# A change to a kernel

A Trainium2 kernel in Tile for eight cores. Each change is traced through the code before it is run; then its result is given, and at the end why.

## The inputs

From the reference program:

~~~python
kernel_name = 'mk_vit_tower_d1_tok_img256_r4_7624f6'
~~~

The reference program's inputs, by name, type and shape, before any split over the cores:

~~~text
x: bfloat16 [4, 64, 64, 64]
L0_tok_conv1_w: bfloat16 [16, 64]
L0_tok_conv1_b: bfloat16 [16]
L0_tok_bn_gamma: bfloat16 [16]
L0_tok_bn_beta: bfloat16 [16]
L0_tok_bn_mean: bfloat16 [16]
L0_tok_bn_var: bfloat16 [16]
L0_tok_conv2_w: bfloat16 [9, 16]
L0_tok_conv2_b: bfloat16 [9]
L0_attn_Wq: bfloat16 [64, 64]
L0_attn_bq: bfloat16 [64]
L0_attn_Wk: bfloat16 [64, 64]
L0_attn_bk: bfloat16 [64]
L0_attn_Wv: bfloat16 [64, 64]
L0_attn_bv: bfloat16 [64]
L0_attn_Wo: bfloat16 [64, 64]
L0_attn_bo: bfloat16 [64]
L0_ffn_gate_w: bfloat16 [64, 8]
L0_ffn_gate_b: bfloat16 [8]
L0_ffn_w1: bfloat16 [8, 64, 256]
L0_ffn_b1: bfloat16 [8, 256]
L0_ffn_w2: bfloat16 [8, 256, 64]
L0_ffn_b2: bfloat16 [8, 64]
~~~

## The kernel

This version passes the check below.

~~~python
import numpy as np
import ml_dtypes
import concourse.bass as bass
import concourse.tile as tile
from concourse import mybir
from concourse.libnrt import PhysicalAddress, logical_to_physical_core_id
from concourse.replica_groups import get_dma_mask_from_physical
F32 = mybir.dt.float32
BF = mybir.dt.bfloat16
AF = mybir.ActivationFunctionType
OP = mybir.AluOpType
AX = mybir.AxisListType
ET = mybir.EngineType
G = [list(range(8))]
BIG = 1.0e30
CAP = 2560
def input_shard_spec():
    return {"x": (("core_a", "core_b"), None, None, None)}
def _route(arm, r):
    me = arm.logical
    p = logical_to_physical_core_id(me - me % 8 + r, arm.node_id_4)
    q = PhysicalAddress.from_phys(p)
    return q.pnc, q.rid, get_dma_mask_from_physical(int(arm) % 128, p)
def _mask_between(arm, src, dst):
    base = arm.logical - arm.logical % 8
    a = logical_to_physical_core_id(base + src, arm.node_id_4)
    b = logical_to_physical_core_id(base + dst, arm.node_id_4)
    return get_dma_mask_from_physical(a, b)
def _consts():
    p = np.arange(128)
    ident = np.eye(128, dtype=np.float32)
    key = (p % 32) * 4 + p // 32
    lt = (key[:, None] < key[None, :]).astype(np.float32)
    bdiag = (p[:, None] // 32 == p[None, :] // 32).astype(np.float32)
    tie = np.zeros((128, 128), np.float32)
    tie[:, 0:8] = 8 - np.arange(8)[None, :]
    tie[0:8, 8:16] = np.eye(8)
    tie[0:8, 16:24] = -BIG * (1 - np.eye(8))
    tie[0, 32] = 1.0
    return np.concatenate([ident, lt, bdiag, tie], axis=1).astype(ml_dtypes.bfloat16)
def kernel(tc, ins, outs):
    nc = tc.nc
    V, S, T, P = nc.vector, nc.scalar, nc.tensor, nc.gpsimd
    mm = T.matmul
    out = outs[0]
    cst_d = nc.inline_tensor(_consts(), name="cst_d")
    before = (np.arange(8)[None, :] < np.arange(8)[:, None]).astype(np.float32)
    bef_d = nc.inline_tensor(before.astype(ml_dtypes.bfloat16), name="bef_d")
    with (
        tc.sbuf_pool(name="sb", bufs=1) as sb,
        tc.sbuf_pool(name="wk", bufs=2) as wk,
        tc.psum_pool(name="ps", bufs=1) as ps,
    ):
        def t(shape, dt, name):
            return sb.tile(shape, dt, name=name)
        def psS():
            return ps.tile([128, 1024], F32, name="Sx", tag="S", bufs=2)
        def psH(shape=(128, 512), dt=F32):
            return ps.tile(list(shape), dt, name="Hx", tag="H", bufs=2)
        UY = [ps.tile([128, 512], F32, name=f"UY{h}") for h in range(2)]
        pid = nc.sync.partition_id()
        xin = ins["x"]
        xc = t([64, 4, 2, 512], BF, "xc")
        xcv = xin[0].rearrange("c (q g r) w -> c q g (r w)", q=4, g=2)
        xo = t([128, 18, 64], BF, "xo")
        V.memset(xo[0:32, 0:1, :], 0.0)
        V.memset(xo[96:128, 17:18, :], 0.0)
        chan = bass.ds((pid % 2) * 32, 32)
        w1row = t([16, 64], BF, "w1row")
        prow = t([1, 5, 16], BF, "prow")
        c2in = t([9, 17], BF, "c2in")
        cst = t([128, 512], BF, "cst")
        S.dma_start(out=cst[:], in_=cst_d[:, :])
        P.dma_start(out=w1row[:], in_=ins["L0_tok_conv1_w"][:, :])
        for k, nm in enumerate(("conv1_b", "bn_gamma", "bn_beta", "bn_mean", "bn_var")):
            P.dma_start(out=prow[:, k, :], in_=ins["L0_tok_" + nm][:].unsqueeze(0))
        nc.sync.dma_start(out=xc[:, :, 0, :], in_=xcv[:, :, 0, :])
        S.dma_start(out=xc[:, :, 1, :], in_=xcv[:, :, 1, :])
        for q in range(4):
            lo, hi = q * 16 - 1, q * 16 + 17
            a, b = max(lo, 0), min(hi, 64)
            nc.sync.dma_start(
                out=xo[q * 32:q * 32 + 32, a - lo:a - lo + b - a, :],
                in_=xin[0, chan, a:b, :])
        P.dma_start(out=c2in[:, 0:16], in_=ins["L0_tok_conv2_w"][:, :])
        P.dma_start(out=c2in[:, 16:17], in_=ins["L0_tok_conv2_b"][:].unsqueeze(1))
        ident = cst[:, 0:128]
        lt = cst[:, 128:256]
        bdiag = cst[:, 256:384]
        tie = cst[:, 384:392]
        def col(v):
            return v[:].unsqueeze(1)
        wqkv = t([64, 3, 64], BF, "wqkv")
        bqkv = t([64, 3, 1], BF, "bqkv")
        for k, nm in enumerate("qkv"):
            S.dma_start(out=wqkv[:, k, :], in_=ins["L0_attn_W" + nm][:, :])
            P.dma_start(out=bqkv[:, k, :], in_=col(ins["L0_attn_b" + nm]))
        wo = t([64, 64], BF, "wo")
        S.dma_start(out=wo[:], in_=ins["L0_attn_Wo"][:, :])
        bo_bc = t([128, 64], BF, "bo_bc")
        P.dma_start(out=bo_bc[:], in_=ins["L0_attn_bo"][:].unsqueeze(0).to_broadcast([128, 64]))
        gw = t([64, 8], BF, "gw")
        P.dma_start(out=gw[:], in_=ins["L0_ffn_gate_w"][:, :])
        gb_bc = t([128, 8], BF, "gb_bc")
        P.dma_start(out=gb_bc[:], in_=ins["L0_ffn_gate_b"][:].unsqueeze(0).to_broadcast([128, 8]))
        w1 = t([128, 8, 256], BF, "w1")
        for h in range(2):
            nc.sync.dma_start(out=w1[64 * h:64 * h + 64], in_=ins["L0_ffn_w1"][:, :, :].rearrange("e d f -> d e f"))
        b1r = t([8, 256], BF, "b1r")
        P.dma_start(out=b1r[:], in_=ins["L0_ffn_b1"][:, :])
        w2 = t([128, 8, 2, 64], BF, "w2")
        for c in range(2):
            S.dma_start(out=w2[:, :, c, :], in_=ins["L0_ffn_w2"][:, c * 128:c * 128 + 128, :].rearrange("e f d -> f e d"))
        b2p = t([64, 64], BF, "b2p")
        P.memset(b2p[:], 0.0)
        P.dma_start(out=b2p[0:8, :], in_=ins["L0_ffn_b2"][:, :])
        bef = t([128, 8], BF, "bef")
        nc.sync.dma_start(out=bef[:], in_=bef_d[bass.ds(pid, 1), :].to_broadcast([128, 8]))
        eps = t([128, 1], F32, "eps")
        V.memset(eps[:], 1e-5)
        one1 = t([1, 1], F32, "one1")
        V.memset(one1[:], 1.0)
        Yt = t([128, 16, 66], BF, "Yt")
        P.memset(Yt[:], 0.0)
        ones = t([128, 128], BF, "ones")
        P.memset(ones[:], 1.0)
        ptr = psH((128, 1024), BF)
        T.transpose(ptr[0:64, 0:16], w1row[:], ident[0:16, 0:16])
        w1T = t([64, 32], BF, "w1T")
        V.memset(w1T[:], 0.0)
        V.tensor_copy(w1T[:, 0:16], ptr[0:64, 0:16])
        pf = t([1, 5, 16], F32, "pf")
        V.tensor_copy(pf[:], prow[:])
        srow = t([1, 16], F32, "srow")
        half = t([1, 16], F32, "half")
        V.memset(half[:], -0.5)
        V.tensor_scalar(srow[:], pf[:, 4, :], 1e-5, None, op0=OP.add)
        P.tensor_tensor(srow[:], srow[:], half[:], op=OP.pow)
        V.tensor_mul(srow[:], srow[:], pf[:, 1, :])
        brow = t([1, 16], F32, "brow")
        V.tensor_sub(brow[:], pf[:, 0, :], pf[:, 3, :])
        V.tensor_mul(brow[:], brow[:], srow[:])
        V.tensor_add(brow[:], brow[:], pf[:, 2, :])
        exprow = t([1, 2, 4, 32], F32, "exprow")
        V.memset(exprow[:], 0.0)
        V.memset(exprow[:, 1, :, 16:17], 1.0)
        V.tensor_copy(exprow[:, 0, :, 0:16], srow[:].unsqueeze(1).to_broadcast([1, 4, 16]))
        V.tensor_copy(exprow[:, 1, :, 0:16], brow[:].unsqueeze(1).to_broadcast([1, 4, 16]))
        psb = psH()
        for k in range(2):
            mm(psb[:, k:k + 1], exprow[:, k, :, :].rearrange("a q o -> a (q o)"), one1[:], start=True, stop=True)
        sbias = t([128, 2], F32, "sbias")
        V.tensor_copy(sbias[:], psb[:, 0:2])
        c2x = t([9, 4, 32], BF, "c2x")
        V.memset(c2x[:], 0.0)
        V.tensor_copy(c2x[:, :, 0:17], c2in[:].unsqueeze(1).to_broadcast([9, 4, 17]))
        pc2 = psH()
        mm(pc2[:, 0:9], c2x[:].rearrange("k q o -> k (q o)"), ident[0:9, 0:9], start=True, stop=True)
        c2s = t([128, 9], F32, "c2s")
        V.tensor_copy(c2s[:], pc2[:, 0:9])
        stat = t([128, 9, 128], BF, "stat")
        V.tensor_tensor(stat[:], c2s[:].unsqueeze(2).to_broadcast([128, 9, 128]),
                        bdiag.unsqueeze(1).to_broadcast([128, 9, 128]), op=OP.mult)
        pconv = psS()
        for g in range(2):
            for q in range(4):
                mm(pconv[q * 32:q * 32 + 32, g * 512:g * 512 + 512], w1T[:], xc[:, q, g, :],
                   start=True, stop=True, tile_position=(0, q * 32))
            S.activation(Yt[:, g * 8:g * 8 + 8, 1:65],
                         pconv[:, g * 512:g * 512 + 512].rearrange("p (r w) -> p r w", w=64),
                         AF.Relu, bias=sbias[:, 1:2], scale=sbias[:, 0:1])
        hps = [UY[0], UY[1]]
        for g in range(4):
            for i in range(3):
                wd = psS()
                for j in range(3):
                    mm(wd[:, j * 256:j * 256 + 256], stat[:, i * 3 + j, :],
                       Yt[:, 4 * g:4 * g + 4, 2 - j:66 - j], start=True, stop=True)
                pr = wk.tile([128, 3, 4, 64], BF, name="pr")
                V.tensor_tensor(pr[:].rearrange("p j r w -> p j (r w)"),
                                xo[:, i + 4 * g:i + 4 * g + 4, :].rearrange("p r w -> p (r w)").unsqueeze(1).to_broadcast([128, 3, 256]),
                                wd[:, 0:768].rearrange("p (j f) -> p j f", j=3), op=OP.mult)
                ho = hps[g // 2][:, (g % 2) * 256:(g % 2) * 256 + 256].rearrange("p (r w) -> p r w", w=64)
                mm(ho, ident, pr[:, 1, :, :], start=(i == 0), stop=False, skip_group_check=True)
                mm(ho[:, :, 1:64], ident, pr[:, 0, :, 0:63], start=False, stop=False, skip_group_check=True)
                mm(ho[:, :, 0:63], ident, pr[:, 2, :, 1:64], start=False, stop=(i == 2), skip_group_check=True)
        h0b = t([128, 16, 64], F32, "h0b")
        xx = t([128, 2, 1024], BF, "xx")
        xk = xx[:, 0, :].rearrange("p (t w) -> p t w", w=64)
        xT = xx[:, 1, :].rearrange("p (u k) -> p u k", k=128)
        V.memset(xk[:, :, 63:64], 1.0)
        def norm_stats(srcs, n, nm, on_act):
            st = wk.tile([128, n, 6], F32, name="st" + nm)
            for k in range(n):
                V.bn_stats(st[:, k, :], srcs(k))
            mean = wk.tile([128, n], F32, name="mean" + nm)
            var = wk.tile([128, n], F32, name="var" + nm)
            d = wk.tile([128, n], F32, name="d" + nm)
            V.tensor_add(mean[:], st[:, :, 1], st[:, :, 4])
            V.tensor_sub(d[:], st[:, :, 1], st[:, :, 4])
            V.tensor_add(var[:], st[:, :, 2], st[:, :, 5])
            V.tensor_mul(d[:], d[:], d[:])
            V.tensor_scalar(d[:], d[:], 0.25, 1e-5, op0=OP.mult, op1=OP.add)
            V.scalar_tensor_tensor(var[:], var[:], 1.0 / 64.0, d[:], op0=OP.mult, op1=OP.add)
            rstd = wk.tile([128, n], F32, name="rstd" + nm)
            P.tensor_tensor(rstd[:], var[:], nhalf[:, 0:n], op=OP.pow)
            nmr = wk.tile([128, n], F32, name="nmr" + nm)
            V.scalar_tensor_tensor(nmr[:], mean[:], -0.5, rstd[:], op0=OP.mult, op1=OP.mult)
            return rstd, nmr
        nhalf = t([128, 16], F32, "nhalf")
        V.memset(nhalf[:], -0.5)
        hv = [hps[k][:].rearrange("p (t w) -> p t w", w=64) for k in range(2)]
        rstd, nmr = norm_stats(lambda k: hps[k // 8][:, (k % 8) * 64:(k % 8) * 64 + 64], 16, "a", True)
        for k in range(16):
            V.tensor_scalar(xk[:, k, 0:63], hv[k // 8][:, k % 8, 0:63], rstd[:, k:k + 1], nmr[:, k:k + 1],
                            op0=OP.mult, op1=OP.add)
        for k in range(2):
            V.tensor_tensor(h0b[:, 8 * k:8 * k + 8, :], hv[k], bo_bc[:].unsqueeze(1).to_broadcast([128, 8, 64]), op=OP.add)
        ptx = psH((128, 1024), BF)
        for u in range(8):
            T.transpose(ptx[:, u * 128:u * 128 + 128], xx[:, 0, u * 128:u * 128 + 128], ident)
        V.tensor_copy(xx[:, 1, :], ptx[:])
        xx2 = t([128, 2, 1024], BF, "xx2")
        with tc.collective(replica_groups=G, shared_outs=[xx2[:]], sems=1, stream="x") as cc:
            for arm in tc.SwitchCoreId([ET.Pool]):
                pnc, rid, msk = _route(arm, arm.logical % 8 ^ 1)
                cc.remote_dma(xx2[:], xx[:], remote_sem=cc.sems[0], pid=pnc, routing_id=rid, dma_engine_mask=msk)
            cc.wait_inc(cc.sems[0], bin(msk).count("1"), acquire=[xx2[:]])
        xkt = [xx[:, 0, :].rearrange("p (t w) -> p t w", w=64), xx2[:, 0, :].rearrange("p (t w) -> p t w", w=64)]
        xTt = [xx[:, 1, :].rearrange("p (u k) -> p u k", k=128), xx2[:, 1, :].rearrange("p (u k) -> p u k", k=128)]
        wf = t([64, 3, 64], F32, "wf")
        wl = t([64, 3], F32, "wl")
        V.tensor_copy(wl[:], wqkv[:, :, 63])
        for k in range(3):
            V.tensor_scalar(wf[:, k, :], wqkv[:, k, :], wl[:, k:k + 1], None, op0=OP.subtract)
        V.tensor_copy(wf[:, 0, 63:64], bqkv[:, 0, :])
        V.tensor_copy(wf[:, 2, 63:64], bqkv[:, 2, :])
        wkm = t([64, 64], F32, "wkm")
        V.tensor_copy(wkm[:], wf[:, 1, :])
        V.tensor_copy(wkm[:, 63:64], bqkv[:, 1, :])
        V.memset(wf[:, 1, 63:64], 0.0)
        wqd = t([64, 2, 64], F32, "wqd")
        V.tensor_copy(wqd[:], wf[:, 0, :].unsqueeze(1).to_broadcast([64, 2, 64]))
        wkd = t([64, 2, 64], F32, "wkd")
        V.tensor_copy(wkd[:], wf[:, 1, :].unsqueeze(1).to_broadcast([64, 2, 64]))
        wvd = t([64, 2, 64], F32, "wvd")
        V.tensor_copy(wvd[:], wf[:, 2, :].unsqueeze(1).to_broadcast([64, 2, 64]))
        wkmd = t([64, 2, 64], F32, "wkmd")
        V.tensor_copy(wkmd[:], wkm[:].unsqueeze(1).to_broadcast([64, 2, 64]))
        e0 = t([64, 1], F32, "e0")
        V.tensor_copy(e0[:], cst[0:64, 416:417])
        pwo = psH((128, 1024), BF)
        T.transpose(pwo[0:64, 0:64], wo[:], ident[0:64, 0:64])
        woT = t([64, 64], F32, "woT")
        V.tensor_copy(woT[:], pwo[0:64, 0:64])
        pw = psH()
        fl = lambda a: a[:].rearrange("d a w -> d (a w)")
        mm(pw[:, 0:128], fl(wqd), fl(wkd), start=True, stop=True)
        mm(pw[:, 128:192], fl(wvd), woT[:], start=True, stop=True)
        mm(pw[:, 192:193], fl(wqd), e0[:], start=True, stop=True)
        mm(pw[:, 193:194], fl(wkmd), e0[:], start=True, stop=True)
        aT = t([128, 128], BF, "aT")
        V.tensor_scalar(aT[:], pw[:, 0:128], 0.125, None, op0=OP.mult)
        wov = t([128, 64], BF, "wov")
        V.tensor_copy(wov[:], pw[:, 128:192])
        mq = t([128, 2], BF, "mq")
        V.tensor_copy(mq[:], pw[:, 192:194])
        gwd = t([64, 8], BF, "gwd")
        V.tensor_copy(gwd[:], gw[:])
        mst = t([128, 8, 256], BF, "mst")
        P.memset(mst[:], 0.0)
        dn = t([8, 16], F32, "dn")
        V.tensor_copy(dn[:], cst[0:8, 392:408])
        b1m = t([8, 8, 256], BF, "b1m")
        for e in range(8):
            P.tensor_scalar(b1m[:, e, :], b1r[:], dn[:, e:e + 1], dn[:, 8 + e:9 + e], op0=OP.mult, op1=OP.add)
        for h in range(2):
            P.tensor_copy(mst[64 * h:64 * h + 8], b1m[:])
        qT = t([128, 16, 128], BF, "qT")
        qTv = qT[:].rearrange("p (u h) k -> p h u k", h=2)
        for n in range(2):
            for h in range(2):
                pq = psH()
                mm(pq[:], aT[64 * h:64 * h + 64, :], xT[64 * h:64 * h + 64, 4 * n:4 * n + 4, :], start=True, stop=True)
                V.tensor_copy(qTv[:, h, 4 * n:4 * n + 4, :], pq[:].rearrange("p (u k) -> p u k", k=128))
        pm = [psH(), psH()]
        for k in range(16):
            h = k % 2
            mm(pm[h][:, (k // 2) * 2:(k // 2) * 2 + 2], xT[64 * h:64 * h + 64, k // 2, :], mq[64 * h:64 * h + 64, :], start=True, stop=True)
        msk2 = t([128, 16, 2], F32, "msk2")
        for h in range(2):
            V.tensor_scalar(msk2[:].rearrange("p (u h) c -> p h u c", h=2)[:, h],
                            pm[h][:, 0:16].rearrange("p (u c) -> p u c", c=2), 0.0, None, op0=OP.not_equal)
        rmask = t([128, 16], F32, "rmask")
        V.tensor_mul(rmask[:], msk2[:, :, 0], msk2[:, :, 1])
        h1 = t([128, 16, 64], F32, "h1")
        ysc = t([128, 16, 64], F32, "ysc")
        oneh = t([128, 16, 8], BF, "oneh")
        prb = t([128, 16], F32, "prb")
        ohp = [t([128, 4, 2, 64], BF, f"ohp{k}") for k in range(2)]
        for o in ohp:
            P.memset(o[:], 0.0)
        def attention(b):
            tiles = slice(4 * b, 4 * b + 4)
            steps = []
            for s in range(2):
                for u in range(0, 8, 2):
                    for h in range(2):
                        steps.append((s, h, (u, u + 1)))
            for n, (s, h, us) in enumerate(steps):
                st = psS()
                for k, u in enumerate(us):
                    mm(st[:, k * 512:k * 512 + 512], xTt[s][64 * h:64 * h + 64, u, :],
                       qT[64 * h:64 * h + 64, tiles, :], start=True, stop=True)
                pt = wk.tile([128, 1024], BF, name="pt", bufs=4)
                S.activation(pt[:], st[:], AF.Exp)
                for k, u in enumerate(us):
                    for q in range(4):
                        for r in range(2):
                            mm(UY[r][:, q * 64:q * 64 + 64],
                               pt[64 * r:64 * r + 64, k * 512 + q * 128:k * 512 + q * 128 + 128],
                               xkt[s][64 * r:64 * r + 64, 2 * u + h, :],
                               start=(n == 0 and k == 0 and q == 0), stop=(n == 15 and k == 1), skip_group_check=True)
        def ffn(b):
            tl = slice(4 * b, 4 * b + 4)
            u = wk.tile([128, 4, 64], F32, name="u")
            V.tensor_copy(u[:].rearrange("p t w -> p (t w)"), UY[0][:, 0:256])
            V.tensor_tensor(u[:].rearrange("p t w -> p (t w)"), u[:].rearrange("p t w -> p (t w)"), UY[1][:, 0:256], op=OP.add)
            rz = wk.tile([128, 4], F32, name="rz")
            V.reciprocal(rz[:], u[:, :, 63])
            V.tensor_mul(rz[:], rz[:], rmask[:, tl])
            un = wk.tile([128, 4, 64], BF, name="un")
            V.tensor_tensor(un[:], u[:], rz[:].unsqueeze(2).to_broadcast([128, 4, 64]), op=OP.mult)
            pt = psH((128, 1024), BF)
            for k in range(2):
                T.transpose(pt[:, k * 128:k * 128 + 128], un[:, 2 * k:2 * k + 2, :].rearrange("p t w -> p (t w)"), ident)
            unT = wk.tile([128, 2, 128], BF, name="unT")
            V.tensor_copy(unT[:].rearrange("p a k -> p (a k)"), pt[:, 0:256])
            pa = [psH(), psH()]
            for k in range(4):
                h = k % 2
                mm(pa[h][:, (k // 2) * 64:(k // 2) * 64 + 64], unT[64 * h:64 * h + 64, k // 2, :], wov[64 * h:64 * h + 64, :], start=True, stop=True)
            for h in range(2):
                sel = lambda a: a[:, 4 * b:4 * b + 4, :].rearrange("p (u h) w -> p h u w", h=2)[:, h]
                V.tensor_tensor(sel(h1), pa[h][:, 0:128].rearrange("p (u w) -> p u w", w=64), sel(h0b), op=OP.add)
            rstd, nmr = norm_stats(lambda k: h1[:, 4 * b + k, :], 4, "b", False)
            x2 = wk.tile([128, 4, 2, 64], BF, name="x2")
            for k in range(4):
                V.tensor_scalar(x2[:, k], h1[:, 4 * b + k, :].unsqueeze(1).to_broadcast([128, 2, 64]),
                                rstd[:, k:k + 1], nmr[:, k:k + 1], op0=OP.mult, op1=OP.add)
            pt = psH((128, 1024), BF)
            for k in range(4):
                T.transpose(pt[:, k * 128:k * 128 + 128], x2[:, k].rearrange("p a w -> p (a w)"), ident)
            x2T = wk.tile([128, 512], BF, name="x2T")
            V.tensor_copy(x2T[:], pt[:, 0:512])
            pg = psH()
            for k in range(4):
                mm(pg[:, k * 8:k * 8 + 8], x2T[0:64, k * 128:k * 128 + 128], gwd[:], start=True, stop=True)
            lg = wk.tile([128, 4, 8], F32, name="lg")
            V.tensor_tensor(lg[:], pg[:, 0:32].rearrange("p (t e) -> p t e", e=8), gb_bc[:].unsqueeze(1).to_broadcast([128, 4, 8]), op=OP.add)
            mx = wk.tile([128, 4], F32, name="mx")
            V.tensor_reduce(mx[:], lg[:], axis=AX.X, op=OP.max)
            lm = wk.tile([128, 4, 8], F32, name="lm")
            V.tensor_tensor(lm[:], lg[:], mx[:].unsqueeze(2).to_broadcast([128, 4, 8]), op=OP.subtract)
            ex = wk.tile([128, 4, 8], F32, name="ex")
            S.activation(ex[:], lm[:], AF.Exp)
            eq = wk.tile([128, 4, 8], F32, name="eq")
            V.scalar_tensor_tensor(eq[:], lm[:], 0.0, tie.unsqueeze(1).to_broadcast([128, 4, 8]), op0=OP.is_equal, op1=OP.mult)
            V.tensor_reduce(mx[:], eq[:], axis=AX.X, op=OP.max)
            V.tensor_tensor(oneh[:, tl, :], eq[:], mx[:].unsqueeze(2).to_broadcast([128, 4, 8]), op=OP.is_equal)
            op_ = ohp[b % 2]
            V.tensor_copy(op_[:, :, :, 0:8], oneh[:, tl, :].unsqueeze(2).to_broadcast([128, 4, 2, 8]))
            sm = wk.tile([128, 4], F32, name="sm")
            V.tensor_reduce(sm[:], ex[:], axis=AX.X, op=OP.add)
            V.reciprocal(prb[:, tl], sm[:])
            pt = psH((128, 1024), BF)
            for k in range(4):
                T.transpose(pt[:, k * 128:k * 128 + 128], op_[:, k].rearrange("p a w -> p (a w)"), ident)
            ohT = wk.tile([128, 512], BF, name="ohT")
            V.tensor_copy(ohT[:], pt[:, 0:512])
            hm = wk.tile([128, 16, 512], BF, name="hm")
            for j in range(16):
                e, c, h = j // 2, j % 2, j % 2
                hs = slice(64 * h, 64 * h + 64)
                ph = psH()
                mm(ph[:], w1[hs, e, c * 128:c * 128 + 128], x2T[hs, :], start=True, stop=False)
                mm(ph[:], mst[hs, e, c * 128:c * 128 + 128], ohT[hs, :], start=False, stop=True)
                V.tensor_scalar(hm[:, j, :], ph[:], 0.0, None, op0=OP.max)
            py = [psH(), psH()]
            for q in range(4):
                for j in range(16):
                    for r in range(2):
                        mm(py[r][:, q * 64:q * 64 + 64], hm[64 * r:64 * r + 64, j, q * 128:q * 128 + 128],
                           w2[64 * r:64 * r + 64, j // 2, j % 2, :], start=(j == 0), stop=(j == 15 and r == 1), skip_group_check=True)
                mm(py[0][:, q * 64:q * 64 + 64], ohT[0:64, q * 128:q * 128 + 128], b2p[:], start=False, stop=True, skip_group_check=True)
            y = wk.tile([128, 4, 64], F32, name="y")
            V.tensor_copy(y[:].rearrange("p t w -> p (t w)"), py[0][:, 0:256])
            V.tensor_tensor(y[:].rearrange("p t w -> p (t w)"), y[:].rearrange("p t w -> p (t w)"), py[1][:, 0:256], op=OP.add)
            V.tensor_tensor(ysc[:, tl, :], y[:], prb[:, tl].unsqueeze(2).to_broadcast([128, 4, 64]), op=OP.mult)
        for b in range(4):
            attention(b)
            ffn(b)
        cum = t([128, 16, 8], F32, "cum")
        V.tensor_copy(cum[:, 0, :], oneh[:, 0, :])
        for k in range(1, 16):
            V.tensor_tensor(cum[:, k, :], cum[:, k - 1, :], oneh[:, k, :], op=OP.add)
        cnt = t([128, 8], BF, "cnt")
        V.tensor_copy(cnt[:], cum[:, 15, :])
        allc = t([128, 8, 8], BF, "allc")
        with tc.collective(replica_groups=G, shared_outs=[allc[:]], sems=1, stream="y") as cc:
            inc = cc.remote_dma_broadcast_einops(allc[:], cnt[:], remote_sem=cc.sems[0], repeat="R p f -> S p R f")
            cc.wait_inc(cc.sems[0], inc, acquire=[allc[:]])
        offs = t([128, 8, 8], BF, "offs")
        V.tensor_tensor(offs[:], allc[:], bef[:].unsqueeze(2).to_broadcast([128, 8, 8]), op=OP.mult)
        pp = psH()
        mm(pp[:, 0:8], lt, cnt[:], start=True, stop=False)
        for r in range(8):
            mm(pp[:, 0:8], ones[:], offs[:, r, :], start=False, stop=(r == 7))
        tot = t([128, 16, 8], F32, "tot")
        V.tensor_tensor(tot[:], cum[:], pp[:, 0:8].unsqueeze(1).to_broadcast([128, 16, 8]), op=OP.add)
        kp = t([128, 16, 8], F32, "kp")
        V.scalar_tensor_tensor(kp[:], tot[:], float(CAP), oneh[:], op0=OP.is_le, op1=OP.mult)
        gate = t([128, 16], F32, "gate")
        V.tensor_reduce(gate[:], kp[:], axis=AX.X, op=OP.add)
        ob = t([128, 16, 64], BF, "ob")
        for k in range(16):
            V.scalar_tensor_tensor(ob[:, k, :], ysc[:, k, :], gate[:, k:k + 1], h1[:, k, :], op0=OP.mult, op1=OP.add)
        every = t([128, 8, 1024], BF, "every")
        obf = ob[:].rearrange("p t w -> p (t w)")
        with tc.collective(replica_groups=G, shared_outs=[every[:]], sems=1, stream="z") as cc:
            for arm in tc.SwitchCoreId([ET.Pool]):
                r = arm.logical % 8
                if r:
                    pnc, rid, msk = _route(arm, 0)
                    cc.remote_dma(every[:, r, :], obf, remote_sem=cc.sems[0], pid=pnc, routing_id=rid, dma_engine_mask=msk)
                else:
                    cc.wait_entry_barrier(synchronizes=[every[:]])
                    P.tensor_copy(every[:, 0, :], obf)
                    cc.wait_inc(cc.sems[0], sum(bin(_mask_between(arm, k, 0)).count("1") for k in range(1, 8)), acquire=[every[:]])
        ov = out.rearrange("b (h c q r) w -> b h q c (r w)", h=2, c=32, q=4)
        ev = every[:].rearrange("p (b h) f -> p b h f", h=2)
        with tc.If(nc.partition_id() == 0):
            for b in range(4):
                for h in range(2):
                    for q in range(4):
                        eng = nc.sync if q % 2 else nc.scalar
                        eng.dma_start(out=ov[b, h, q], in_=ev[q * 32:q * 32 + 32, b, h, :])
~~~

## The check

Each version is built for the chip and then run in the instruction-level simulator with its race detector on. The run must end, and the outputs must be finite and agree with the reference within bounds. A version can fail by a data race, a semaphore race, a deadlock, NaN or inf, wrong values, a read of memory that it has not written, or a refusal by the build. The simulator fills memory that was never written with NaN and refuses most reads of bytes that still belong to an earlier tile. Tile gives a tile its slot at its first write; tiles of one tag take their slots in the order in which the code first writes them, while other ready work may be reordered; a deadlock over slots is found when the kernel is built. The race detector takes semaphore waits and drains, with what follows from them, as order. Queue order serves between TensorE's matmuls and transposes, except in the row-tile case below; on another engine it does not order a compute instruction's write after an earlier compute instruction's read, whatever the distance. It also counts as data races, when nothing orders them, two engines on one PSUM bank and 32-partition quadrant, reads included; two matmuls from different row tiles of one tiling mode into one bank and quadrant; and two Pool instructions in which different Q7 cores both read or both write the same 16 partitions, the cores being counted from each operand's start partition. A wait on an engine's compute instruction covers its earlier compute instructions. Most reads of SBUF or PSUM bytes last written under another tensor's name are refused, padding included.

## Change 1, to the kernel above

~~~diff
--- before.py
+++ after.py
@@ -57,7 +57,7 @@
             return ps.tile([128, 1024], F32, name="Sx", tag="S", bufs=2)
         def psH(shape=(128, 512), dt=F32):
             return ps.tile(list(shape), dt, name="Hx", tag="H", bufs=2)
-        UY = [ps.tile([128, 512], F32, name=f"UY{h}") for h in range(2)]
+        UY = ps.tile([128, 1024], F32, name="UY")
         pid = nc.sync.partition_id()
         xin = ins["x"]
         xc = t([64, 4, 2, 512], BF, "xc")
@@ -169,7 +169,7 @@
             S.activation(Yt[:, g * 8:g * 8 + 8, 1:65],
                          pconv[:, g * 512:g * 512 + 512].rearrange("p (r w) -> p r w", w=64),
                          AF.Relu, bias=sbias[:, 1:2], scale=sbias[:, 0:1])
-        hps = [UY[0], UY[1]]
+        hps = [UY[:, 0:512], UY[:, 512:1024]]
         for g in range(4):
             for i in range(3):
                 wd = psS()
@@ -209,7 +209,7 @@
             return rstd, nmr
         nhalf = t([128, 16], F32, "nhalf")
         V.memset(nhalf[:], -0.5)
-        hv = [hps[k][:].rearrange("p (t w) -> p t w", w=64) for k in range(2)]
+        hv = [hps[k].rearrange("p (t w) -> p t w", w=64) for k in range(2)]
         rstd, nmr = norm_stats(lambda k: hps[k // 8][:, (k % 8) * 64:(k % 8) * 64 + 64], 16, "a", True)
         for k in range(16):
             V.tensor_scalar(xk[:, k, 0:63], hv[k // 8][:, k % 8, 0:63], rstd[:, k:k + 1], nmr[:, k:k + 1],
@@ -261,8 +261,10 @@
         mm(pw[:, 193:194], fl(wkmd), e0[:], start=True, stop=True)
         aT = t([128, 128], BF, "aT")
         V.tensor_scalar(aT[:], pw[:, 0:128], 0.125, None, op0=OP.mult)
-        wov = t([128, 64], BF, "wov")
-        V.tensor_copy(wov[:], pw[:, 128:192])
+        wov = t([128, 65], BF, "wov")
+        V.tensor_copy(wov[:, 0:64], pw[:, 128:192])
+        V.tensor_copy(wov[0:64, 64:65], cst[0:64, 63:64])
+        V.tensor_copy(wov[64:128, 64:65], cst[64:128, 127:128])
         mq = t([128, 2], BF, "mq")
         V.tensor_copy(mq[:], pw[:, 192:194])
         gwd = t([64, 8], BF, "gwd")
@@ -296,110 +298,281 @@
         h1 = t([128, 16, 64], F32, "h1")
         ysc = t([128, 16, 64], F32, "ysc")
         oneh = t([128, 16, 8], BF, "oneh")
-        prb = t([128, 16], F32, "prb")
-        ohp = [t([128, 4, 2, 64], BF, f"ohp{k}") for k in range(2)]
-        for o in ohp:
-            P.memset(o[:], 0.0)
-        def attention(b):
-            tiles = slice(4 * b, 4 * b + 4)
-            steps = []
+        lm = t([128, 16, 8], F32, "lm")
+        ohp = t([128, 16, 2, 64], BF, "ohp")
+        P.memset(ohp[:], 0.0)
+        blocks = [(0, 2), (2, 4), (6, 4), (10, 4), (14, 2)]
+        steps = []
+        for b, (t0, nt) in enumerate(blocks):
+            kt = 8 // nt
+            grp = []
             for s in range(2):
-                for u in range(0, 8, 2):
-                    for h in range(2):
-                        steps.append((s, h, (u, u + 1)))
-            for n, (s, h, us) in enumerate(steps):
-                st = psS()
-                for k, u in enumerate(us):
-                    mm(st[:, k * 512:k * 512 + 512], xTt[s][64 * h:64 * h + 64, u, :],
-                       qT[64 * h:64 * h + 64, tiles, :], start=True, stop=True)
-                pt = wk.tile([128, 1024], BF, name="pt", bufs=4)
-                S.activation(pt[:], st[:], AF.Exp)
-                for k, u in enumerate(us):
-                    for q in range(4):
-                        for r in range(2):
-                            mm(UY[r][:, q * 64:q * 64 + 64],
-                               pt[64 * r:64 * r + 64, k * 512 + q * 128:k * 512 + q * 128 + 128],
-                               xkt[s][64 * r:64 * r + 64, 2 * u + h, :],
-                               start=(n == 0 and k == 0 and q == 0), stop=(n == 15 and k == 1), skip_group_check=True)
-        def ffn(b):
-            tl = slice(4 * b, 4 * b + 4)
-            u = wk.tile([128, 4, 64], F32, name="u")
-            V.tensor_copy(u[:].rearrange("p t w -> p (t w)"), UY[0][:, 0:256])
-            V.tensor_tensor(u[:].rearrange("p t w -> p (t w)"), u[:].rearrange("p t w -> p (t w)"), UY[1][:, 0:256], op=OP.add)
+                for u in range(0, 8, 2 if b == 0 else kt):
+                    if b == 0:
+                        grp.append([(s, h, u + k) for h in range(2) for k in range(2)])
+                    else:
+                        for h in range(2):
+                            grp.append([(s, h, u + k) for k in range(kt)])
+            for n, keys in enumerate(grp):
+                steps.append((b, n, len(grp), keys))
+        NS = len(steps)
+        sts, pts = {}, {}
+        UYv = UY[:].rearrange("p (r c) -> p r c", r=2)
+        def qk_ops(g):
+            b, n, N, keys = steps[g]
+            t0, nt = blocks[b]
+            w = nt * 128
+            st = psS()
+            sts[g] = st
+            def one(k):
+                s, h, u = keys[k]
+                mm(st[:, k * w:k * w + w], xTt[s][64 * h:64 * h + 64, u, :],
+                   qT[64 * h:64 * h + 64, t0:t0 + nt, :], start=True, stop=True)
+            order = range(len(keys))
+            if b == 0:
+                order = [0, 2, 1, 3]
+            return [lambda k=k: one(k) for k in order]
+        def emit_exp(g):
+            pt = wk.tile([128, 1024], BF, name="pt", bufs=5)
+            S.activation(pt[:], sts.pop(g)[:], AF.Exp)
+            pts[g] = pt
+        def emit_pv(g):
+            b, n, N, keys = steps[g]
+            t0, nt = blocks[b]
+            pt = pts.pop(g)
+            for k, (s, h, u) in enumerate(keys):
+                for q in range(nt):
+                    for r in range(2):
+                        c = (k * nt + q) * 128
+                        mm(UYv[:, r, q * 64:q * 64 + 64], pt[64 * r:64 * r + 64, c:c + 128],
+                           xkt[s][64 * r:64 * r + 64, 2 * u + h, :],
+                           start=(n == 0 and k == 0 and q == 0), stop=(n == N - 1 and k == len(keys) - 1),
+                           skip_group_check=True)
+        x2Ts, ohTs, hms = {}, {}, {}
+        def chain(b, fast):
+            t0, nt = blocks[b]
+            tl = slice(t0, t0 + nt)
+            hn = nt // 2
+            E = V if fast else P
+            uc = wk.tile([128, 2, nt * 64], BF, name="uc", tag="uc")
+            V.tensor_copy(uc[:], UYv[:, :, 0:nt * 64])
+            yield
+            pt = psH()
+            for k in range(hn):
+                for r in range(2):
+                    mm(pt[:, k * 128:k * 128 + 128], uc[:, r, k * 128:k * 128 + 128], ident, start=(r == 0), stop=(r == 1))
+            unT = wk.tile([128, hn, 128], BF, name="unT", tag="unT")
+            V.tensor_copy(unT[:].rearrange("p a k -> p (a k)"), pt[:, 0:hn * 128])
+            yield
+            pa = [psH(), psH()]
+            for k in range(nt):
+                h = k % 2
+                mm(pa[h][:, (k // 2) * 65:(k // 2) * 65 + 65], unT[64 * h:64 * h + 64, k // 2, :], wov[64 * h:64 * h + 64, :], start=True, stop=True)
             rz = wk.tile([128, 4], F32, name="rz")
-            V.reciprocal(rz[:], u[:, :, 63])
-            V.tensor_mul(rz[:], rz[:], rmask[:, tl])
-            un = wk.tile([128, 4, 64], BF, name="un")
-            V.tensor_tensor(un[:], u[:], rz[:].unsqueeze(2).to_broadcast([128, 4, 64]), op=OP.mult)
+            rzv = rz[:, 0:nt].rearrange("p (u h) -> p h u", h=2)
+            pav = [pa[h][:, 0:hn * 65].rearrange("p (u w) -> p u w", w=65) for h in range(2)]
+            for h in range(2):
+                V.reciprocal(rzv[:, h], pav[h][:, :, 64])
+            V.tensor_mul(rz[:, 0:nt], rz[:, 0:nt], rmask[:, tl])
+            st = wk.tile([128, 4, 6], F32, name="stb")
+            for k in range(nt):
+                V.scalar_tensor_tensor(h1[:, t0 + k, :], pav[k % 2][:, k // 2, 0:64], rz[:, k:k + 1], h0b[:, t0 + k, :], op0=OP.mult, op1=OP.add)
+            for k in range(nt):
+                V.bn_stats(st[:, k, :], h1[:, t0 + k, :])
+            mean = wk.tile([128, 4], F32, name="meanb")
+            var = wk.tile([128, 4], F32, name="varb")
+            d = wk.tile([128, 4], F32, name="db")
+            rstd = wk.tile([128, 4], F32, name="rstdb")
+            nn = slice(0, nt)
+            E.tensor_tensor(d[:, nn], st[:, nn, 1], st[:, nn, 4], op=OP.subtract)
+            E.tensor_tensor(var[:, nn], st[:, nn, 2], st[:, nn, 5], op=OP.add)
+            E.tensor_tensor(d[:, nn], d[:, nn], d[:, nn], op=OP.mult)
+            E.tensor_scalar(d[:, nn], d[:, nn], 0.25, 1e-5, op0=OP.mult, op1=OP.add)
+            E.tensor_scalar(var[:, nn], var[:, nn], 1.0 / 64.0, None, op0=OP.mult)
+            E.tensor_tensor(var[:, nn], var[:, nn], d[:, nn], op=OP.add)
+            P.tensor_tensor(rstd[:, nn], var[:, nn], nhalf[:, nn], op=OP.pow)
+            E.tensor_tensor(mean[:, nn], st[:, nn, 1], st[:, nn, 4], op=OP.add)
+            E.tensor_scalar(mean[:, nn], mean[:, nn], 0.5, None, op0=OP.mult)
+            x2 = wk.tile([128, 4, 2, 64], BF, name="x2")
+            for k in range(nt):
+                E.tensor_scalar(x2[:, k], h1[:, t0 + k, :].unsqueeze(1).to_broadcast([128, 2, 64]),
+                                mean[:, k:k + 1], rstd[:, k:k + 1], op0=OP.subtract, op1=OP.mult)
+            yield
+            if not fast:
+                yield
+                yield
             pt = psH((128, 1024), BF)
-            for k in range(2):
-                T.transpose(pt[:, k * 128:k * 128 + 128], un[:, 2 * k:2 * k + 2, :].rearrange("p t w -> p (t w)"), ident)
-            unT = wk.tile([128, 2, 128], BF, name="unT")
-            V.tensor_copy(unT[:].rearrange("p a k -> p (a k)"), pt[:, 0:256])
-            pa = [psH(), psH()]
-            for k in range(4):
-                h = k % 2
-                mm(pa[h][:, (k // 2) * 64:(k // 2) * 64 + 64], unT[64 * h:64 * h + 64, k // 2, :], wov[64 * h:64 * h + 64, :], start=True, stop=True)
-            for h in range(2):
-                sel = lambda a: a[:, 4 * b:4 * b + 4, :].rearrange("p (u h) w -> p h u w", h=2)[:, h]
-                V.tensor_tensor(sel(h1), pa[h][:, 0:128].rearrange("p (u w) -> p u w", w=64), sel(h0b), op=OP.add)
-            rstd, nmr = norm_stats(lambda k: h1[:, 4 * b + k, :], 4, "b", False)
-            x2 = wk.tile([128, 4, 2, 64], BF, name="x2")
-            for k in range(4):
-                V.tensor_scalar(x2[:, k], h1[:, 4 * b + k, :].unsqueeze(1).to_broadcast([128, 2, 64]),
-                                rstd[:, k:k + 1], nmr[:, k:k + 1], op0=OP.mult, op1=OP.add)
-            pt = psH((128, 1024), BF)
-            for k in range(4):
+            for k in range(nt):
                 T.transpose(pt[:, k * 128:k * 128 + 128], x2[:, k].rearrange("p a w -> p (a w)"), ident)
             x2T = wk.tile([128, 512], BF, name="x2T")
-            V.tensor_copy(x2T[:], pt[:, 0:512])
+            x2Ts[b] = x2T
+            V.tensor_copy(x2T[:, 0:nt * 128], pt[:, 0:nt * 128])
+            yield
             pg = psH()
-            for k in range(4):
+            for k in range(nt):
                 mm(pg[:, k * 8:k * 8 + 8], x2T[0:64, k * 128:k * 128 + 128], gwd[:], start=True, stop=True)
             lg = wk.tile([128, 4, 8], F32, name="lg")
-            V.tensor_tensor(lg[:], pg[:, 0:32].rearrange("p (t e) -> p t e", e=8), gb_bc[:].unsqueeze(1).to_broadcast([128, 4, 8]), op=OP.add)
+            V.tensor_tensor(lg[:, nn], pg[:, 0:nt * 8].rearrange("p (t e) -> p t e", e=8), gb_bc[:].unsqueeze(1).to_broadcast([128, nt, 8]), op=OP.add)
             mx = wk.tile([128, 4], F32, name="mx")
-            V.tensor_reduce(mx[:], lg[:], axis=AX.X, op=OP.max)
-            lm = wk.tile([128, 4, 8], F32, name="lm")
-            V.tensor_tensor(lm[:], lg[:], mx[:].unsqueeze(2).to_broadcast([128, 4, 8]), op=OP.subtract)
-            ex = wk.tile([128, 4, 8], F32, name="ex")
-            S.activation(ex[:], lm[:], AF.Exp)
+            V.tensor_reduce(mx[:, nn], lg[:, nn], axis=AX.X, op=OP.max)
+            V.tensor_tensor(lm[:, tl], lg[:, nn], mx[:, nn].unsqueeze(2).to_broadcast([128, nt, 8]), op=OP.subtract)
             eq = wk.tile([128, 4, 8], F32, name="eq")
-            V.scalar_tensor_tensor(eq[:], lm[:], 0.0, tie.unsqueeze(1).to_broadcast([128, 4, 8]), op0=OP.is_equal, op1=OP.mult)
-            V.tensor_reduce(mx[:], eq[:], axis=AX.X, op=OP.max)
-            V.tensor_tensor(oneh[:, tl, :], eq[:], mx[:].unsqueeze(2).to_broadcast([128, 4, 8]), op=OP.is_equal)
-            op_ = ohp[b % 2]
-            V.tensor_copy(op_[:, :, :, 0:8], oneh[:, tl, :].unsqueeze(2).to_broadcast([128, 4, 2, 8]))
-            sm = wk.tile([128, 4], F32, name="sm")
-            V.tensor_reduce(sm[:], ex[:], axis=AX.X, op=OP.add)
-            V.reciprocal(prb[:, tl], sm[:])
+            V.scalar_tensor_tensor(eq[:, nn], lm[:, tl], 0.0, tie.unsqueeze(1).to_broadcast([128, nt, 8]), op0=OP.is_equal, op1=OP.mult)
+            V.tensor_reduce(mx[:, nn], eq[:, nn], axis=AX.X, op=OP.max)
+            V.tensor_tensor(oneh[:, tl, :], eq[:, nn], mx[:, nn].unsqueeze(2).to_broadcast([128, nt, 8]), op=OP.is_equal)
+            V.tensor_copy(ohp[:, tl, :, 0:8], oneh[:, tl, :].unsqueeze(2).to_broadcast([128, nt, 2, 8]))
+            yield
             pt = psH((128, 1024), BF)
-            for k in range(4):
-                T.transpose(pt[:, k * 128:k * 128 + 128], op_[:, k].rearrange("p a w -> p (a w)"), ident)
+            for k in range(nt):
+                T.transpose(pt[:, k * 128:k * 128 + 128], ohp[:, t0 + k].rearrange("p a w -> p (a w)"), ident)
             ohT = wk.tile([128, 512], BF, name="ohT")
-            V.tensor_copy(ohT[:], pt[:, 0:512])
-            hm = wk.tile([128, 16, 512], BF, name="hm")
-            for j in range(16):
-                e, c, h = j // 2, j % 2, j % 2
-                hs = slice(64 * h, 64 * h + 64)
-                ph = psH()
-                mm(ph[:], w1[hs, e, c * 128:c * 128 + 128], x2T[hs, :], start=True, stop=False)
-                mm(ph[:], mst[hs, e, c * 128:c * 128 + 128], ohT[hs, :], start=False, stop=True)
-                V.tensor_scalar(hm[:, j, :], ph[:], 0.0, None, op0=OP.max)
-            py = [psH(), psH()]
-            for q in range(4):
+            ohTs[b] = ohT
+            V.tensor_copy(ohT[:, 0:nt * 128], pt[:, 0:nt * 128])
+            hms[b] = wk.tile([128, 16, 512], BF, name="hm")
+            yield
+        def chunk_ops(b, j, h, ph):
+            n = blocks[b][1] * 128
+            e, c = j // 2, j % 2
+            hs = slice(64 * h, 64 * h + 64)
+            return [lambda: mm(ph, w1[hs, e, c * 128:c * 128 + 128], x2Ts[b][hs, 0:n], start=True, stop=False),
+                    lambda: mm(ph, mst[hs, e, c * 128:c * 128 + 128], ohTs[b][hs, 0:n], start=False, stop=True)]
+        def w2_ops(b, Y, first):
+            t0, nt = blocks[b]
+            hm = hms[b]
+            for q in range(nt):
+                yc = lambda r: Y[r][:, q * 64:q * 64 + 64]
                 for j in range(16):
                     for r in range(2):
-                        mm(py[r][:, q * 64:q * 64 + 64], hm[64 * r:64 * r + 64, j, q * 128:q * 128 + 128],
-                           w2[64 * r:64 * r + 64, j // 2, j % 2, :], start=(j == 0), stop=(j == 15 and r == 1), skip_group_check=True)
-                mm(py[0][:, q * 64:q * 64 + 64], ohT[0:64, q * 128:q * 128 + 128], b2p[:], start=False, stop=True, skip_group_check=True)
-            y = wk.tile([128, 4, 64], F32, name="y")
-            V.tensor_copy(y[:].rearrange("p t w -> p (t w)"), py[0][:, 0:256])
-            V.tensor_tensor(y[:].rearrange("p t w -> p (t w)"), y[:].rearrange("p t w -> p (t w)"), py[1][:, 0:256], op=OP.add)
-            V.tensor_tensor(ysc[:, tl, :], y[:], prb[:, tl].unsqueeze(2).to_broadcast([128, 4, 64]), op=OP.mult)
-        for b in range(4):
-            attention(b)
-            ffn(b)
+                        mm(yc(r), hm[64 * r:64 * r + 64, j, q * 128:q * 128 + 128], w2[64 * r:64 * r + 64, j // 2, j % 2, :],
+                           start=(j == 0 and first), stop=(j == 15 and r == 1), skip_group_check=True)
+                    if j % 8 == 7:
+                        if j == 15:
+                            mm(yc(0), ohTs[b][0:64, q * 128:q * 128 + 128], b2p[:], start=False, stop=True, skip_group_check=True)
+                        yield
+        def y_evac(b, Y):
+            t0, nt = blocks[b]
+            tl = slice(t0, t0 + nt)
+            y = wk.tile([128, 256], F32, name="y")
+            V.tensor_copy(y[:, 0:nt * 64], Y[0][:, 0:nt * 64])
+            V.tensor_tensor(ysc[:, tl, :].rearrange("p t w -> p (t w)"), y[:, 0:nt * 64], Y[1][:, 0:nt * 64], op=OP.add)
+        with tc.manual_schedule(engines={ET.PE, ET.Activation, ET.DVE, ET.Pool}):
+            chains = []
+            chunks = []
+            ready = []
+            w2gen = None
+            hold = []
+            ycols = [UYv[:, r, 256:512] for r in range(2)]
+            for f in qk_ops(0):
+                f()
+            emit_exp(0)
+            for g in range(NS):
+                b, n, N, keys = steps[g]
+                t0, nt = blocks[b]
+                qs = qk_ops(g + 1) if g + 1 < NS else []
+                hq = steps[g + 1][3][0][1] if g + 1 < NS else 0
+                cs, now = [], []
+                room = 512
+                while chunks and blocks[chunks[0][0]][1] * 128 <= room:
+                    bb, j = chunks.pop(0)
+                    room -= blocks[bb][1] * 128
+                    ph = psH()
+                    now.append((bb, j, ph))
+                    cs += chunk_ops(bb, j, 1 - hq, ph[:, 0:blocks[bb][1] * 128])
+                for k in range(max(len(qs), len(cs))):
+                    if k < len(qs):
+                        qs[k]()
+                    if k < len(cs):
+                        cs[k]()
+                if g + 1 < NS:
+                    emit_exp(g + 1)
+                for bb, j, ph in now:
+                    w = blocks[bb][1] * 128
+                    V.tensor_scalar(hms[bb][:, j, 0:w], ph[:, 0:w], 0.0, None, op0=OP.max)
+                    if j == 15:
+                        ready.append(bb)
+                if n == 0 and b > 0:
+                    emit_pv(g - 1)
+                    c = (b - 1, chain(b - 1, False))
+                    next(c[1])
+                    chains.append(c)
+                elif n >= 2:
+                    if n == 2:
+                        emit_pv(g - 2)
+                    emit_pv(g - 1)
+                for c in list(chains):
+                    if n == 0 and c[0] == b - 1:
+                        continue
+                    try:
+                        next(c[1])
+                    except StopIteration:
+                        chains.remove(c)
+                        chunks += [(c[0], j) for j in range(16)]
+                if w2gen is None and ready and n >= 3 and blocks[ready[0]][1] * 2 <= N - 1 - n and not (ready[0] >= 3):
+                    w2b = ready.pop(0)
+                    w2gen = w2_ops(w2b, ycols, False)
+                if w2gen is not None:
+                    try:
+                        next(w2gen)
+                    except StopIteration:
+                        y_evac(w2b, ycols)
+                        w2gen = None
+            emit_pv(NS - 1)
+            assert w2gen is None, w2gen
+            last = chain(len(blocks) - 1, True)
+            next(last)
+            chains.append((len(blocks) - 1, last))
+            flip = 0
+            def pair(bb, j):
+                w = blocks[bb][1] * 128
+                ph = psS()
+                ops = [chunk_ops(bb, j + h, h, ph[:, h * 512:h * 512 + w]) for h in range(2)]
+                for k in range(2):
+                    for h in range(2):
+                        ops[h][k]()
+                o = hms[bb][:, j:j + 2, 0:w]
+                i = ph[:].rearrange("p (h c) -> p h c", h=2)[:, :, 0:w]
+                return o, i
+            def finish_w2(bb):
+                Y = [psH(), psH()]
+                for _ in w2_ops(bb, Y, True):
+                    pass
+                y_evac(bb, Y)
+            while chains or chunks or ready:
+                for c in list(chains):
+                    try:
+                        next(c[1])
+                    except StopIteration:
+                        chains.remove(c)
+                        chunks += [(c[0], j) for j in range(16)]
+                if ready:
+                    finish_w2(ready.pop(0))
+                for _ in range(2):
+                    if not chunks:
+                        break
+                    bb, j = chunks[0]
+                    del chunks[0]
+                    if j % 2 == 0:
+                        del chunks[0]
+                        o, i = pair(bb, j)
+                    else:
+                        w = blocks[bb][1] * 128
+                        ph = psS()
+                        for f in chunk_ops(bb, j, 0, ph[:, 0:w]):
+                            f()
+                        o, i = hms[bb][:, j, 0:w], ph[:, 0:w]
+                    if flip:
+                        S.activation(o, i, AF.Relu)
+                    else:
+                        V.tensor_scalar(o, i, 0.0, None, op0=OP.max)
+                    flip ^= 1
+                    if j >= 14:
+                        ready.append(bb)
+            ex = t([128, 16, 8], F32, "ex")
+            S.activation(ex[:], lm[:], AF.Exp)
+            sm = t([128, 16], F32, "sm")
+            prb = t([128, 16], F32, "prb")
+            V.tensor_reduce(sm[:], ex[:], axis=AX.X, op=OP.add)
+            V.reciprocal(prb[:], sm[:])
         cum = t([128, 16, 8], F32, "cum")
         V.tensor_copy(cum[:, 0, :], oneh[:, 0, :])
         for k in range(1, 16):
@@ -422,6 +595,7 @@
         V.scalar_tensor_tensor(kp[:], tot[:], float(CAP), oneh[:], op0=OP.is_le, op1=OP.mult)
         gate = t([128, 16], F32, "gate")
         V.tensor_reduce(gate[:], kp[:], axis=AX.X, op=OP.add)
+        V.tensor_mul(gate[:], gate[:], prb[:])
         ob = t([128, 16, 64], BF, "ob")
         for k in range(16):
             V.scalar_tensor_tensor(ob[:, k, :], ysc[:, k, :], gate[:, k:k + 1], h1[:, k, :], op0=OP.mult, op1=OP.add)
~~~

### Trace

1. The diff, in order.
   - `UY` becomes one [128, 1024] F32 PSUM tile (two banks). `hps` and `hv` become slices of it.
   - `wov` grows to 65 columns, the last filled from identity columns 63 and 127 of `cst`.
   - `lm` and `ohp` become whole-kernel tiles; `prb` moves to the end.
   - `blocks` and `steps` replace four blocks by five. `pt` gets 5 buffers.
   - `qk_ops`, `emit_exp`, `emit_pv`, `chain`, `chunk_ops`, `w2_ops` and `y_evac` are generators or emitters. Tags in `wk` (bufs=2): `uc`, `unT`, `x2`, `x2T`, `ohT`, `hm`, `y` and small ones.
   - A `tc.manual_schedule` loop over `g`, then a tail loop, fixes the order on PE, Activation, DVE and Pool.
   - `gate` is multiplied by `prb`.

2. PSUM space. `UY` takes 2 banks, `S` 2 x 2, `H` 2 x 1: eight, as before.

3. Step table. Block 0 (nt=2): s in 2, u in 0,2,4,6, one group of 4 keys, so 8 steps. Blocks 1 to 3 (nt=4, kt=2): 2 x 4 x 2 = 16 steps of 2 keys. Block 4 (nt=2, kt=4): 2 x 2 x 2 = 8 steps of 4 keys. Each block covers 32 keys, and NS = 64. `emit_pv` index `c = (k*nt+q)*128` agrees with the width `w = nt*128` in `qk_ops`.

4. Row tiles in one bank? In block 0, keys 0 and 1 have h=0 at columns 0:512, and keys 2 and 3 have h=1 at 512:1024: one row tile per bank. In block 4 all four keys share h. In `emit_pv` and `w2_ops`, row tile r always writes bank r, and the `b2p` product uses rows 0:64 into bank 0. `chunk_ops` in the loop puts each chunk, both products, on one row tile of its own `psH`. No collision appears.

5. Can `w2_ops(..., ycols, False)` work without any start? The Trainium skill's PSUM page says a start clears the written bits of the whole 2 KiB bank, and a matmul without it overwrites where the bit is clear. Block b's first PV matmul (emitted at n=2) clears both banks; W2 begins at `n >= 3`. Its first touch of columns 256:512 overwrites and later ones add. One W2 run per block is needed for this to hold; step 7 counts them.

6. Pace of a chain. `chain(b-1, False)` gets its first `next` at n=0 of block b, then one per step, since the loop skips it at n=0. Segments: n=0 `uc`; n=1 `unT`; n=2 `pa` to `x2`; n=3 and n=4 the two bare yields; n=5 `x2T`; n=6 gate; n=7 `ohT` and the `hm` tile; n=8 StopIteration, when 16 chunks are appended. Chunks are taken at the top of a step, so the first runs at n=9.

7. Chunks and W2, block by block.
   - Block 1: chunks of block 0, two per step (2 x 256 = 512). n=9..15 does 14; block 2, n=0 does the last two, so `ready = [0]`. At block 2, n=3, 4 <= 12, and W2(0) runs n=3..7 and evacuates.
   - Block 2: chunks of block 1 cost 512, one per step. n=9..15 does j=0..6. Block 3, n=0 does j=7, and n=8 does j=15. `ready = [1]` arises at block 3, n=8.
   - The test is `blocks[ready[0]][1] * 2 <= N - 1 - n`: 4*2 = 8 against 16-1-8 = 7. False, and it stays false as n grows. In block 4 N is 8, and at n=3 the right side is 4: false again.
   - So W2(1) is not emitted in the loop at all. The `assert w2gen is None` holds. Only W2(0) used `ycols`, so step 5 closes.

8. Does anything needed before the tail depend on W2(1)? W2(1) reads `hms[1]` and, at j=15, `ohTs[b][0:64, ...]`, that is, `ohT` of block 1. The declaration is `ohT = wk.tile([128, 512], BF, name="ohT")` in a pool with `bufs=2`. The first writes, in code order:
   - `ohT`0 at block 1, n=7: slot A.
   - `ohT`1 at block 2, n=7: slot B.
   - `ohT`2 at block 3, n=7: slot A, which is free after W2(0) at block 2, n=7.
   - `ohT`3 at block 4, n=7: slot B, which needs every reader of `ohT`1 to be done.
   The last reader of `ohT`1 is W2(1), and that comes after this write in the code.

9. Could W2(1) still go ahead on PE while DVE waits? The blocked instruction is `V.tensor_copy(ohT[:, 0:nt * 128], pt[...])` of chain 3. The order on DVE is fixed by `manual_schedule`, and after it comes `next(last)`, which emits `V.tensor_copy(uc[:], UYv[...])` for block 4. On PE, after `emit_pv(NS - 1)`, the first tail iteration calls `next` on `last` before the `if ready` line. Its `mm(pt..., uc[:, r, ...], ident)` needs that `uc`. Only after those matmuls does `finish_w2(1)` place its PE instructions. So DVE waits for W2(1), W2(1) stands on PE behind the `unT` matmuls, and these wait for `uc` on DVE behind the blocked copy. The cycle is closed. Both engines are in the `engines` set, so no reordering opens it.

10. Is the count at n=8 sensitive to an error of one? It is: readiness at n=7 would pass (8 <= 8). The recheck counts yields of `chain`: one after `uc`, one after `unT`, one after `x2`, two more under `if not fast`, one after `x2T`, one after `ohp`, one after `hm`: eight. The ninth `next` falls at n=8. The tail's branch for an odd j agrees with this count, since block 2 does 7 + 8 = 15 chunks and leaves (2, 15). The finding stands.

11. Remaining tags, briefly. `hm`3 is first written in the tail after `finish_w2(1)`, `x2T`3 after chunk (1,15), and `x2T`4 after chunk (2,15); these would be freed in time. `ohT`4 comes after `finish_w2(2)`. `pt` has at most three live of five. `psH` tiles are each read in the segment that writes them. New Pool operands (`st`, `d`, `h1`, `mean`, `x2`) are all in SBUF, as the rule on PSUM requires. `ex` and `lm` are written for all 16 tiles before the final exp. Column 64 of `wov` is written on both halves, and it picks the row sum held in column 63.

12. Weighing: the slot cycle on `ohT` follows from program order and is the same on every schedule. Nothing found earlier fails, and no race or wrong value was found beside it. The forecast is a deadlock over the third reuse of `ohT`, met when the build places the slots.

Verdict before the run: it deadlocks (chance of passing: 5 in 100).

### Result

The version deadlocked.

~~~text
concourse.bass_interp.DeadlockException: Deadlock detected!
Tile ohT_2904 (needed by I-2905, InstTensorCopy from kernel.py::430) is waiting for a slot of tag 'ohT' (without tag= or offset=, a tile's tag is its name) of pool 'wk' (bufs=2); all of that tag's slots are held by ohT_1942, ohT_2417.
If the tiles on a line above must be live at the same time, raise bufs= for their tag or give some of them another tag.
Core 0, ins I-2924, InstTensorCopy from kernel.py::358 deadlocked waiting for instruction I-2905, InstTensorCopy from kernel.py::430 to start in instruction I-2924
Core 0, ins I-2926, InstMatmult from kernel.py::363 deadlocked waiting for instruction I-2924, InstTensorCopy from kernel.py::358 to complete in instruction I-2926
Core 0, ins I-2927, InstMatmult from kernel.py::363 deadlocked waiting for instruction I-2924, InstTensorCopy from kernel.py::358 to complete in instruction I-2927
Core 0, ins I-2927, InstMatmult from kernel.py::363 deadlocked waiting for instruction I-2926, InstMatmult from kernel.py::363 to start in instruction I-2927
Core 0, ins I-2929, InstTensorCopy from kernel.py::365 deadlocked waiting for instruction I-2927, InstMatmult from kernel.py::363 to complete in instruction I-2929
Core 0, ins I-2929, InstTensorCopy from kernel.py::365 deadlocked waiting for instruction I-2924, InstTensorCopy from kernel.py::358 to start in instruction I-2929
Core 0, ins I-2932, InstMatmult from kernel.py::446 deadlocked waiting for instruction I-2926, InstMatmult from kernel.py::363 to start in instruction I-2932
Core 0, ins I-2932, InstMatmult from kernel.py::446 deadlocked waiting for instruction I-2927, InstMatmult from kernel.py::363 to start in instruction I-2932
Core 0, ins I-2933, InstMatmult from kernel.py::446 deadlocked waiting for instruction I-2932, InstMatmult from kernel.py::446 to start in instruction I-2933
Core 0, ins I-2934, InstMatmult from kernel.py::446 deadlocked waiting for instruction I-2926, Ins
~~~

## Trying a fix

Steps 8 and 9 found this fault. The message's ohT_2904, wanted by I-2905, is block 3's; ohT_1942 and ohT_2417 are blocks 1 and 2; I-2924 is the `uc` copy, and I-2926 and I-2927 its matmuls. Three tiles must live together, so the tag needs three slots.

~~~diff
--- before.py
+++ after.py
@@ -426,5 +426,5 @@
             for k in range(nt):
                 T.transpose(pt[:, k * 128:k * 128 + 128], ohp[:, t0 + k].rearrange("p a w -> p (a w)"), ident)
-            ohT = wk.tile([128, 512], BF, name="ohT")
+            ohT = wk.tile([128, 512], BF, name="ohT", bufs=3)
             ohTs[b] = ohT
             V.tensor_copy(ohT[:, 0:nt * 128], pt[:, 0:nt * 128])
~~~

Block 3's `ohT` takes the slot of block 0, whose W2 ended in block 2. Block 4's takes that of block 1, freed by `finish_w2(1)` in the first tail round, four rounds earlier. The cost is 1 KiB per partition. `hm` and `x2T` recount as sufficient with two slots. What remains is that the tail and the numbers have not been run: a race or a rounding change from the bf16 `uc` could still show. Chance of passing: 87 in 100.

The patched version passed the check.

The run confirms that one more `ohT` slot ends the deadlock, that two slots suffice for `x2T` and `hm`, and that the outputs agree with the reference; the patched version was not run on a chip. The patch cures the fault and adds no order. It gives up 1 KiB per partition and no overlap. The loop's budget test is another place to mend; no run tried it.

## Why change 1 failed

When all of a tag's slots are held, Tile makes the first write of a new tile wait until a slot of its tag is released by the last use of an earlier tile; this follows from the check's slot rule and the message. With a fixed order on both engines, that last use must not stand behind the write. Before the change, `ffn(b)` placed every reader of its `ohT` before the next block's `ohT` was written, so two slots sufficed.

On a chip. The build stops while the instructions are being ordered, so no program exists and nothing reaches a chip.

The trace in hindsight. The forecast was right, and by the real cause. Steps 7 to 9 decided it, and they hold.

Step 11 is false in "`pt` has at most three live of five": at n=2 `emit_exp(g + 1)` comes before `emit_pv(g - 2)`, so four are live, still within five. Step 11 also says "`ex` and `lm` are written for all 16 tiles before the final exp": `ex` is that exp's own output; `lm` alone is written earlier.

Step 12 is false in "the third reuse of `ohT`": block 2's tile is the first reuse and block 3's the second.

Step 5 is inexact in "Block b's first PV matmul (emitted at n=2) clears both banks": `start` is set for r=0 and for r=1, so two matmuls clear one bank each. Its conclusion stands.

The deadlock bears out the yield count of step 10. The patched version's pass bears out step 11 on `hm` and `x2T`: only `ohT` needed another slot.

To carry over. When a fixed schedule postpones a consumer by a budget test, evaluate that test at the step where the work becomes ready and at the steps after it. Then count the tiles of each tag still awaiting that consumer against `bufs` at the next first write, and see whether the consumer stands behind that write, directly or through instructions of other engines that wait for it.
